# A change to a kernel

A Trainium2 kernel in raw Bass. Each change is traced through the code before it is run; then its result is given, and at the end why.

## The inputs

From the reference program:

~~~python
kernel_name = 'mk_xattn_ffn_d1_seqx_r4_e65c50'
~~~

The reference program's inputs, by name, type and shape:

~~~text
x: float32 [4, 512, 512]
fside_BxS2xS2_0: float32 [4, 512, 512]
ctx_1024: float32 [4, 512, 256]
L0_ffn_router_w: float32 [512, 8]
L0_ffn_gate_proj: float32 [8, 512, 256]
L0_ffn_up_proj: float32 [8, 512, 256]
L0_ffn_down_proj: float32 [8, 256, 512]
~~~

## The kernel

This version passes the check below. Parts that the changes do not touch are left out, as marked.

~~~python
from contextlib import ExitStack
from functools import partial
import concourse.bass as bass
from concourse import mybir
F32 = mybir.dt.float32
F16 = mybir.dt.float16
BF16 = mybir.dt.bfloat16
I32 = mybir.dt.int32
ALU = mybir.AluOpType
ACT = mybir.ActivationFunctionType
AX = mybir.AxisListType
P = 128
LN_EPS = 1e-5
EPS = 1e-6
QMAX = 127.0
ROUND = 12582912.0
X_SCALE = 256.0
# ... lines 18 to 30 stand in the diff
            "scores B", "rows 1", "scores A", "a transposed", "w2 scale row", "w2 transposed", "product 2", "x transposed",
            "w1 transposed", "w1 scale row"]
TWO_AHEAD = {
    "load x", "load w1", "load w2", "load expert 0", "high 0", "low 0", "load expert 1", "high 1", "low 1",
# ... lines 35 to 45 left out
class Signals:
    def __init__(self, nc, ctx):
        self.nc, self.ctx, self.made = nc, ctx, {}
# ... lines 49 to 52 left out
class Ring:
    def __init__(self, psum, filled, taken, batches, order, taker_orders, uses):
        self.psum, self.filled, self.taken, self.batches, self.uses = psum, filled, taken, batches, uses
        self.order = [name for name in order if name in uses]
        assert sum(uses.values()) % 2 == 0
        for other in taker_orders:
            assert [name for name in other if name in uses] == self.order
# ... lines 60 to 71 left out
        n, bank = self.before(stage, u, b)
# ... lines 73 to 75 left out
    def empty(self, eng, stage, u, b):
        n, bank = self.before(stage, u, b)
# ... lines 78 to 81 left out
def upto(b, per_batch, j=None):
    return b * per_batch + (per_batch if j is None else j + 1)
def is_first(b):
    return isinstance(b, int) and b == 0
def block_kernel(nc, x, w1, w2, router_w, gate_w, up_w, down_w, out):
    B, T, D = x.shape
    O1 = w1.shape[1]
    I = w2.shape[2]
    E, _, F = gate_w.shape
    J = T // P
    C = D // P
    IC = I // P
    FC = F // P
    NT = B * J
    N = B * T
    TOPK = 2
    TILES = (N * TOPK + E * (P - 1)) // P
# ... lines 99 to 105 stand in the diff
        def ps(name):
            return ctx.enter_context(nc.psum_tensor(name, [P, 2, 512], F32))
        sem = Signals(nc, ctx)
        gu_hi = sb("gu_hi", [P, E, C, 2 * F], F16)
        gu_lo = sb("gu_lo", [P, E, C, 2 * F], BF16)
# ... lines 111 to 117 stand in the diff
        rw = sb("rw", [P, C, E], F32)
# ... lines 119 to 131 stand in the diff
            return t[:, b] if isinstance(b, int) else t[:, bass.ds(b, 1)].squeeze(1)
        def row_of(t, b):
            return t[b] if isinstance(b, int) else t[bass.ds(b, 1)].squeeze(0)
        zeros = sb("zeros", [P, D], F32)
        part1 = ExitStack()
        def tmp(name, shape, dt):
            return part1.enter_context(nc.sbuf_tensor(name, shape, dt))
# ... lines 139 to 146 left out
        av = tmp("av", [P, J, I], F32)
        rows2 = tmp("rows2", [P, 2, I], F32)
        row_w2 = tmp("row_w2", [P, D], F32)
        aqT = tmp("aqT", [P, IC, T], BF16)
# ... lines 151 to 157 stand in the diff
        mv = tmp("mv", [P, 2, J, 2], F32)
        rstd = tmp("rstd", [P, 2, J], F32)
        shift = tmp("shift", [P, 2, J], F32)
        amax = [tmp(f"amax{k}", [P, 2, n], F32) for k, n in ((0, C), (1, IC))]
        ratio = [tmp(f"ratio{k}", [P, n], F32) for k, n in ((0, C), (1, IC))]
        smooth = [tmp(f"smooth{k}", [P, 2, n], F32) for k, n in ((0, C), (1, IC))]
        rmax = tmp("rmax", [P, 2, 2, J], F32)
        scale = tmp("scale", [P, 2, 2, J], F32)
# ... lines 166 to 172 stand in the diff
                       down_w.rearrange("e (c p) d -> e p c d", p=P))
        def staged(m):
            return stage[:, m % 3].rearrange("p (c f) -> p c f", c=C if m % 3 < 2 else FC)
        def parts(b, m):
            e = b * EPB + m // 3
            if m % 3 < 2:
                cols = slice(m % 3 * F, (m % 3 + 1) * F)
# ... lines 180 to 204 left out
        def _(sp):
            sp.dma_start(rw[:], router_w.rearrange("(c p) e -> p c e", p=P)).then_inc(sem("router_in"), 16)
            def load_x(b):
                if not is_first(b):
                    sp.wait_ge(sem("xn_ready"), upto(b, J) - J)
                sp.dma_start(x_in[:], row_of(x_dram, b)).then_inc(sem("x_in"), 16)
            def load_w1(b):
                if not is_first(b):
                    sp.wait_ge(ring_q.filled, ring_q.before("w1 transposed", C - 1, b - 1)[0] + 1)
                sp.dma_start(w1_in[:], row_of(w1_dram, b)).then_inc(sem("w1_in"), 16)
            def load_w2(b):
                if not is_first(b):
                    sp.wait_ge(ring_q.filled, ring_q.before("w2 transposed", IC - 1, b - 1)[0] + 1)
# ... lines 218 to 226 stand in the diff
                    sp.wait_ge(sem("lo_done"), upto(b, PPB, m) - 3)
                sp.dma_start(staged(m), row_of(expert_dram[m % 3], b * EPB + m // 3)).then_inc(sem(f"stage_in{m % 3}"), 16)
# ... lines 229 to 245 stand in the diff
            pool.memset(identf[:], 0.0).then_inc(sem("blank"), 1)
            pool.memset(below[:], 1.0).then_inc(sem("blank"), 1)
            pool.memset(power[:, 0], -0.5).then_inc(sem("constants"), 1)
            pool.memset(power[:, 1], 0.5).then_inc(sem("constants"), 1)
            pool.wait_ge(sem("blank"), 2)
            pool.affine_select(out=identf[:], in_=identf[:], compare_op=ALU.not_equal, fill=1.0, base=0,
                               pattern=[[-1, P]], channel_multiplier=1).then_inc(sem("constants"), 1)
# ... lines 253 to 259 stand in the diff
                hi, lo = parts(b, m)
                pool.wait_ge(sem("hi_done"), upto(b, PPB, m))
                pool.tensor_tensor(lo, staged(m), hi, ALU.subtract).then_inc(sem("lo_done"), 1)
            def root(out_ap, in_ap, which, ready, done, b):
                pool.wait_ge(ready, upto(b, 1))
                pool.tensor_tensor(out_ap, in_ap, power[:, which, 0:in_ap.shape[1]], ALU.pow).then_inc(done, 1)
            def deviation(which, b):
                root(rstd[:, which], mv[:, which, :, 1], 0, sem(f"var{which}"), sem(f"rstd{which}"), b)
            def smoothing_root(which, b):
                root(smooth[which][:, 1], ratio[which][:], 1, sem(f"ratio{which}"), sem(f"root{which}"), b)
            def smooth_w1(b):
                ring_r.emptied(pool, "rows 1", 1, b)
                for j in range(0, J, J // 2):
                    rows = w1_in[:, j:j + J // 2]
                    pool.tensor_tensor(rows, rows, spread(rows1[:, 1], [P, J // 2, D], 1), ALU.mult).then_inc(sem("ws_ready"), 1)
            def smooth_w2(b):
                ring_r.emptied(pool, "rows 2", 1, b)
                pool.tensor_tensor(w2_in[:], w2_in[:], spread(rows2[:, 1], [P, J, I], 1), ALU.mult).then_inc(sem("ds_ready"), 1)
            def residual(b):
                pool.wait_ge(sem("x_again"), 16 * upto(b, 1))
# ... lines 280 to 295 stand in the diff
            def moments(b, which, src, ready, per_batch):
                for j in range(J):
                    if j < per_batch:
                        dve.wait_ge(ready, upto(b, per_batch, j) * (16 if per_batch == 1 else 1))
                    dve.bn_stats(stats[:, which, j], src[:, j]).then_inc(sem(f"stats{which}"), 1)
                dve.wait_ge(sem(f"stats{which}"), upto(b, J))
# ... lines 302 to 317 left out
            def column_max(stage, dst, chunks, b):
                for c in range(chunks):
                    bank = ring_t.empty(dve, stage, c, b)
# ... lines 321 to 356 left out
            def product1(b):
                ring_r.emptied(dve, "w1 scale row", 0, b)
                if not is_first(b):
                    dve.wait_ge(sem("silu_done"), upto(b, 1) - 1)
                for j in range(J):
                    bank = ring_h.empty(dve, "product 1", j, b)
                    dve.scalar_tensor_tensor(out=h[:, j], in0=bank, scalar=scale[:, 0, 0, j:j + 1], in1=rows1[:, 2],
                                             op0=ALU.mult, op1=ALU.mult).then_inc(ring_h.taken, 1)
            def gate_times_up(b):
                dve.wait_ge(sem("silu_done"), upto(b, 1))
                dve.tensor_tensor(av[:], av[:], h[:, :, I:2 * I], ALU.mult).then_inc(sem("a_ready"), 1)
# ... lines 368 to 374 stand in the diff
                    bank = ring_h.empty(dve, "product 2", j, b)
                    dve.scalar_tensor_tensor(out=xn2[:, j], in0=bank, scalar=scale[:, 1, 0, j:j + 1], in1=row_w2[:],
                                             op0=ALU.mult, op1=ALU.mult).then_inc(ring_h.taken, 1)
# ... lines 378 to 394 left out
        def _(act):
            def normalise(b, which, src, dst, done):
                act.wait_ge(sem(f"shift{which}"), upto(b, 1))
                for j in range(J):
                    act.activation(dst[:, j], src[:, j], ACT.Identity, bias=shift[:, which, j:j + 1],
                                   scale=rstd[:, which, j:j + 1]).then_inc(done, 1)
# ... lines 401 to 417 left out
            def scale_up(which, side, t, cuts, done, b):
                for j in range(J):
                    if j % (J // cuts) == 0:
                        act.wait_ge(sem(f"inv{which}{side}"), upto(b, cuts, j * cuts // J))
                    ins = act.activation(t[:, j], t[:, j], ACT.Identity, bias=ROUND, scale=inv[:, which, side, j:j + 1])
                ins.then_inc(done, 1)
            def take_transposed(stage, dst, chunks, product, b):
                if not is_first(b):
                    act.wait_ge(ring_h.filled, ring_h.before(product, J - 1, b - 1)[0] + 1)
                for c in range(chunks):
                    bank = ring_q.empty(act, stage, c, b)
                    act.activation(dst[:, c], bank, ACT.Identity, bias=-ROUND).then_inc(ring_q.taken, 1)
            def high(m, b):
                hi, _ = parts(b, m)
                act.wait_ge(sem(f"stage_in{m % 3}"), 16 * upto(b, EPB, m // 3))
                act.activation(hi, staged(m), ACT.Copy).then_inc(sem("hi_done"), 1)
            def silu(b):
                if not is_first(b):
# ... lines 436 to 446 stand in the diff
                    act.activation(xn2T[:, pair, j], bank, ACT.Copy).then_inc(ring_q.taken, 1)
            def take_scores(stage, pair, b):
                bank = ring_q.empty(act, stage, 0, b)
                tile = b * J + 2 * pair
                dst = scores[:, tile:tile + 2] if isinstance(b, int) else scores[:, bass.ds(tile, 2)]
                act.activation(dst, bank[:, 0:2 * E].rearrange("p (j e) -> p j e", e=E), ACT.Copy,
                               scale=1.0 / X_SCALE).then_inc(ring_q.taken, 1)
            woven(act, ACT_ORDER,
                  {"normalise 1": normalise1, "rows 1": partial(smoothing_rows, "rows 1", (("xs_ready", 2), ("ws_ready", 2)), rows1),
# ... lines 456 to 458 left out
                   "w1 scale row": partial(scale_row, "w1 scale row", "product 1", rows1[:, 2]), "silu": silu,
                   "rows 2": partial(smoothing_rows, "rows 2", (("as_ready", 1), ("ds_ready", 1)), rows2),
                   "a up": partial(scale_up, 1, 0, av, 1, sem("aq_up")), "w2 up": partial(scale_up, 1, 1, w2_in, 1, sem("dq_up")),
# ... lines 462 to 475 stand in the diff
                for c in range(chunks):
                    bank = ring.fill(pe, stage, c, b)
                    for j in range(J):
                        ins = pe.transpose(bank[:, j * P:(j + 1) * P], src[:, j, c * P:(c + 1) * P], identf[:])
                    ins.then_inc(ring.filled, 1)
            def as_row(stage, u, b, columns):
                bank = ring_r.fill(pe, stage, u, b)
                n = columns.shape[1]
                for c in range(n):
                    ins = pe.transpose(bank[:, c * P:(c + 1) * P], columns[:, c:c + 1].to_broadcast([P, P]), identf[:])
# ... lines 486 to 493 left out
            def product(stage, lhs, rhs, sources, b):
                for source in sources:
                    ring_q.emptied(pe, source, lhs.shape[1] - 1, b)
                for j in range(J):
                    bank = ring_h.fill(pe, stage, j, b)
# ... lines 499 to 502 left out
                pe.wait_ge(sem("xn2_ready"), upto(b, J, 2 * pair + 1))
# ... lines 504 to 520 left out
            def loaded(stage, src, chunks, ready):
                def run(b):
                    pe.wait_ge(ready, 16 * upto(b, 1))
                    for c in range(chunks):
                        bank = ring_t.fill(pe, stage, c, b)
                        for j in range(J):
                            ins = pe.transpose(bank[:, j * P:(j + 1) * P], src[:, j, c * P:(c + 1) * P], identf[:])
                        ins.then_inc(ring_t.filled, 1)
                return run
            woven(pe, PE_ORDER,
                  {"w1 columns": loaded("w1 columns", w1_in, C, sem("w1_in")),
# ... lines 532 to 537 left out
                   "w2 columns": loaded("w2 columns", w2_in, IC, sem("w2_in")),
# ... lines 539 to 541 left out
                   "w2 transposed": quantised("w2 transposed", w2_in, IC, sem("dq_up")),
                   "w2 scale row": partial(scale_row, "w2 scale row", 1, 1),
                   "product 2": partial(product, "product 2", aqT, dqT, ("a transposed", "w2 transposed")),
                   "tokens A": partial(tokens, "tokens A", 0), "tokens B": partial(tokens, "tokens B", 1),
# ... lines 546 to 554 stand in the diff
        token = buf("token", [P, K, NT], F16)
        pad_row = buf("pad_row", [P, 1])
        prob = buf("prob", [P, NT, E])
        work = buf("work", [P, NT, E])
        best = buf("best", [P, K, NT])
        pick = buf("pick", [P, K, NT])
        chosen = buf("chosen", [P, K, NT, E])
        mask = buf("mask", [P, NT, E], BF16)
        total = buf("total", [P, NT])
        count = buf("count", [P, E])
# ... lines 565 to 570 left out
        slots = buf("slots", [P, K, NT * E])
        tile_of = buf("tile_of", [P, K, NT], F16)
        lane_of = buf("lane_of", [P, K, NT], F16)
# ... lines 574 to 618 stand in the diff
            iota(tile_number[:], [[1, TILES]], 0, 0)
            pool.memset(no_later[:], 1.0).then_inc(sem("ones_made"), 1)
            pool.wait_ge(sem("ones_made"), 1)
# ... lines 622 to 668 stand in the diff
            def then(ins):
                steps[0] += 1
                ins.then_inc(sem("route"), 1)
                dve.wait_ge(sem("route"), steps[0])
            shape = [P, NT, E]
            dve.wait_ge(sem("numbers"), 5)
            then(dve.tensor_reduce(total[:], scores[:], AX.X, ALU.max))
            dve.tensor_tensor(work[:], scores[:], spread(total[:], shape, 2), ALU.subtract).then_inc(sem("shifted"), 1)
# ... lines 677 to 712 left out
            for k in range(K):
                cols = slice(k * NT, (k + 1) * NT)
                dve.tensor_tensor(in_lane[:, :, cols], number[:, :, cols], spread(lane_of[:, k], [P, P, NT], 1), ALU.is_equal)
                then(dve.tensor_tensor(in_tile[:, :, cols], number[:, 0:TILES, cols], per_tile(tile_of, k), ALU.is_equal))
                dve.tensor_tensor(packed[:, 0, :, cols], in_tile[:, :, cols], per_tile(token, k), ALU.mult)
                dve.tensor_tensor(packed[:, 1, :, cols], in_tile[:, :, cols], per_tile(weight_hi, k), ALU.mult)
                dve.tensor_tensor(packed[:, 2, :, cols], in_tile[:, :, cols], per_tile(weight_lo, k), ALU.mult).then_inc(sem("packed"), 1)
# ... lines 720 to 727 stand in the diff
            dve.scalar_tensor_tensor(out=gather_at[:], in0=table[:, 0:TILES], scalar=-1.0, in1=unused[:], op0=ALU.add,
# ... lines 729 to 756 stand in the diff
            act.activation(prob[:], work[:], ACT.Exp).then_inc(sem("exp_done"), 1)
            act.wait_ge(sem("exp_done"), 1)
# ... lines 759 to 798 stand in the diff
            rank = bank_r[:, 0, 0:(NT + 1) * E].rearrange("p (t e) -> p t e", e=E)
            pe.matmul(rank[:, 0:1], below[:], mask[:, 0:1], start=True, stop=True)
            for t in range(NT):
                ins = pe.matmul(rank[:, t + 1:], onesb[:], mask[:, t:t + 1].to_broadcast([P, NT - t, E]),
# ... lines 803 to 805 left out
            ins.then_inc(sem("ranked"), 1)
            for n in range(K * NT):
                if n % NT == 0:
                    pe.wait_ge(sem("packed"), n // NT + 1)
# ... lines 810 to 877 stand in the diff
    import concourse.bacc as bacc
    from concourse.bass_utils import run_bass_kernel_spmd
    nc = bacc.Bacc("TRN2", target_bir_lowering=False, num_devices=1)
    arrays, args = {}, []
    for name in _INS:
        a = np.ascontiguousarray(inputs[name])
        arrays[f"in_{name}"] = a
        args.append(nc.dram_tensor(f"in_{name}", a.shape, mybir.dt.from_np(a.dtype), kind="ExternalInput").ap())
    B, T, D = arrays["in_x"].shape
    args.append(nc.dram_tensor("out", (B * T + P, D), F32, kind="ExternalOutput").ap())
    block_kernel(nc, *args)
    result = run_bass_kernel_spmd(nc, [arrays], core_ids=[0]).results[0]["out"]
    return result[:B * T].reshape(B, T, D)
~~~

## The check

Each version is built for the chip and then run in the instruction-level simulator with its race detector on. The run must end, and the outputs must be finite and agree with the reference within bounds. A version can fail by a data race, a semaphore race, a deadlock, NaN or inf, wrong values, a read of memory that it has not written, or a refusal by the build. The simulator fills memory that was never written with NaN and refuses most reads of bytes that still belong to an earlier tile.

## Change 1, to the kernel above

~~~diff
--- before.py
+++ after.py
@@ -18,13 +18,13 @@
 A_SCALE = 16.0
 C_SCALE = 1024.0
 SP_ORDER = ["load x", "load expert 0", "load expert 1", "load w1", "store x1", "load expert 2", "load expert 3",
-            "load expert 4", "store halves", "load expert 5", "load x again", "load w2"]
-POOL_ORDER = ["deviation 2", "deviation 1", "low 0", "low 1", "low half", "root 2", "low 2", "root 1", "smooth w2", "low 3",
+            "load expert 4", "store tokens", "load expert 5", "load x again", "load w2"]
+POOL_ORDER = ["deviation 2", "deviation 1", "low 0", "low 1", "root 2", "low 2", "root 1", "smooth w2", "low 3",
               "smooth w1", "low 4", "residual", "low 5"]
 DVE_ORDER = ["moments 2", "moments 1", "shift 2", "product 1", "w2 columns", "gate times up", "shift 1", "a columns",
              "ratio 2", "w1 columns", "smoothing 2", "x columns", "ratio 1", "smooth a", "smoothing 1", "a scales",
              "smooth x", "w2 scales", "x scales", "w1 scales", "product 2"]
-ACT_ORDER = ["high 0", "high 1", "normalise 2", "silu", "high half", "tokens B", "normalise 1", "high 2", "tokens A",
+ACT_ORDER = ["high 0", "high 1", "normalise 2", "silu", "tokens B", "normalise 1", "high 2", "tokens A",
              "rows 2", "high 3", "rows 1", "a up", "high 4", "scores B", "high 5", "scores A", "w2 up", "a transposed",
              "w2 scale row", "w2 transposed", "x up", "w1 up", "x transposed", "w1 transposed", "w1 scale row"]
 PE_ORDER = ["product 1", "w2 columns", "tokens B", "a columns", "tokens A", "w1 columns", "x columns", "rows 2",
@@ -99,7 +99,7 @@
     EPB = E // B
     PPB = 3 * EPB
     assert TILES % 2 == 1 and O1 == T == D and 2 * I == O1 and C * F == FC * D
-    halves_dram = nc.dram_tensor("token_halves", (N + P, 2 * D), F16).ap()
+    tokens_dram = nc.dram_tensor("tokens", (N + P, D), F32).ap()
     with ExitStack() as ctx:
         def sb(name, shape, dt):
             return ctx.enter_context(nc.sbuf_tensor(name, shape, dt))
@@ -111,7 +111,6 @@
         dn_hi = sb("dn_hi", [P, E, FC, D], F16)
         dn_lo = sb("dn_lo", [P, E, FC, D], BF16)
         identf = sb("identf", [P, P], F32)
-        identh = sb("identh", [P, P], F16)
         below = sb("below", [P, P], BF16)
         onesb = sb("onesb", [P, P], BF16)
         power = sb("power", [P, 2, C], F32)
@@ -119,13 +118,13 @@
         scores = sb("scores", [P, NT, E], F32)
         gather_at = sb("gather_at", [P, TILES], I32)
         slot_weight = sb("slot_weight", [P, TILES], F32)
-        gu_at = sb("gu_at", [P, TILES], I32)
-        dn_at = sb("dn_at", [P, TILES], I32)
+        expert_at = sb("expert_at", [P, TILES], I32)
+        scatter_after = sb("scatter_after", [P, TILES], I32)
         bank_t, bank_r, bank_q, bank_h = ps("bank_t"), ps("bank_r"), ps("bank_q"), ps("bank_h")
-        hold_p = sb("hold_p", [P, 1], F32)
+        hold_p = sb("hold_p", [P, TILES], F32)
         hold_v = sb("hold_v", [P, 1], F32)
-        def hold(pool):
-            pool.tensor_tensor(hold_p[:], identf[:, 0:1], identf[:, 0:1], ALU.add)
+        def hold(pool, i):
+            pool.tensor_tensor(hold_p[:, i:i + 1], identf[:, 0:1], identf[:, 0:1], ALU.add)
         def spread(ap, shape, axis):
             return ap.unsqueeze(axis).to_broadcast(shape)
         def at(t, b):
@@ -151,7 +150,6 @@
         dqT = tmp("dqT", [P, IC, D], BF16)
         x1 = tmp("x1", [P, J, D], F32)
         xn2 = tmp("xn2", [P, J, D], F32)
-        halves = tmp("halves", [P, J, 2, D], F16)
         xn2T = tmp("xn2T", [P, 2, 2, D], F32)
         stage = tmp("stage", [P, 3, C * F], F32)
         stats = tmp("stats", [P, 2, J, 6], F32)
@@ -166,7 +164,7 @@
         inv = tmp("inv", [P, 2, 2, J], F32)
         x_dram = x.rearrange("b (p j) d -> b p j d", j=J)
         out_dram = out[0:N].rearrange("(b p j) d -> b p j d", b=B, j=J)
-        halves_out = halves_dram[0:N].rearrange("(b p j) d -> b p (j d)", b=B, j=J)
+        tokens_out = tokens_dram[0:N].rearrange("(b p j) d -> b p j d", b=B, j=J)
         w1_dram = w1.rearrange("b (j p) d -> b p j d", p=P)
         w2_dram = w2.rearrange("b (j p) i -> b p j i", p=P)
         expert_dram = (gate_w.rearrange("e (c p) f -> e p c f", p=P), up_w.rearrange("e (c p) f -> e p c f", p=P),
@@ -218,9 +216,7 @@
                 sp.dma_start(w2_in[:], row_of(w2_dram, b)).then_inc(sem("w2_in"), 16)
             def load_x_again(b):
                 if not is_first(b):
-                    stored = 16 * (upto(b, 1) - 1)
-                    sp.wait_ge(sem("x1_stored"), stored)
-                    sp.wait_ge(sem("halves_stored"), stored)
+                    sp.wait_ge(sem("x1_stored"), 16 * (upto(b, 1) - 1))
                 sp.dma_start(x1[:], row_of(x_dram, b)).then_inc(sem("x_again"), 16)
             def load_expert(m, b):
                 if not (is_first(b) and m < 3):
@@ -229,17 +225,15 @@
             def store_x1(b):
                 sp.wait_ge(sem("x1_ready"), upto(b, J))
                 sp.dma_start(row_of(out_dram, b), x1[:]).then_inc(sem("x1_stored"), 16)
-            def store_halves(b):
-                sp.wait_ge(sem("hi_half"), upto(b, 1))
-                sp.wait_ge(sem("lo_half"), upto(b, 1))
-                sp.dma_start(row_of(halves_out, b), halves[:].rearrange("p j k d -> p (j k d)")).then_inc(sem("halves_stored"), 16)
+            def store_tokens(b):
+                sp.wait_ge(sem("xn2_ready"), upto(b, J))
+                sp.dma_start(row_of(tokens_out, b), xn2[:]).then_inc(sem("tokens_stored"), 16)
             woven(sp, SP_ORDER,
                   {"load x": load_x, "load w1": load_w1, "load w2": load_w2, "load x again": load_x_again,
-                   "store x1": store_x1, "store halves": store_halves,
+                   "store x1": store_x1, "store tokens": store_tokens,
                    **{f"load expert {m}": partial(load_expert, m) for m in range(PPB)}})
             sp.wait_ge(sem("zeroed"), 1)
-            sp.dma_start(out[N:N + P], zeros[:]).then_inc(sem("pad_stored"), 16)
-            sp.dma_start(halves_dram[N:N + P], zeros[:].bitcast(F16)).then_inc(sem("pad_stored"), 16)
+            sp.dma_start(tokens_dram[N:N + P], zeros[:]).then_inc(sem("pad_stored"), 16)
             sp.wait_ge(sem("router_in"), 16)
         @block.gpsimd
         def _(pool):
@@ -253,7 +247,6 @@
             pool.affine_select(out=below[:], in_=below[:], compare_op=ALU.is_gt, fill=0.0, base=0,
                                pattern=[[1, P]], channel_multiplier=-1).then_inc(sem("constants"), 1)
             pool.wait_ge(sem("constants"), 4)
-            pool.tensor_copy(identh[:], identf[:]).then_inc(sem("idents"), 1)
             pool.memset(onesb[:], 1.0).then_inc(sem("constants"), 1)
             pool.memset(zeros[:], 0.0).then_inc(sem("zeroed"), 1)
             def low(m, b):
@@ -280,16 +273,10 @@
                 for j in range(J):
                     ring_h.emptied(pool, "product 2", j, b)
                     pool.tensor_tensor(x1[:, j], x1[:, j], xn2[:, j], ALU.add).then_inc(sem("x1_ready"), 1)
-            def low_half(b):
-                pool.wait_ge(sem("xn2_ready"), upto(b, J))
-                pool.wait_ge(sem("hi_half"), upto(b, 1))
-                if not is_first(b):
-                    pool.wait_ge(sem("halves_stored"), 16 * (upto(b, 1) - 1))
-                pool.tensor_tensor(halves[:, :, 1], xn2[:], halves[:, :, 0], ALU.subtract).then_inc(sem("lo_half"), 1)
             woven(pool, POOL_ORDER,
                   {"deviation 1": partial(deviation, 0), "root 1": partial(smoothing_root, 0), "smooth w1": smooth_w1,
                    "root 2": partial(smoothing_root, 1), "smooth w2": smooth_w2, "residual": residual,
-                   "deviation 2": partial(deviation, 1), "low half": low_half,
+                   "deviation 2": partial(deviation, 1),
                    **{f"low {m}": partial(low, m) for m in range(PPB)}})
         @block.vector
         def _(dve):
@@ -368,7 +355,7 @@
             def product2(b):
                 ring_r.emptied(dve, "w2 scale row", 0, b)
                 if not is_first(b):
-                    dve.wait_ge(sem("lo_half"), upto(b, 1) - 1)
+                    dve.wait_ge(sem("tokens_stored"), 16 * (upto(b, 1) - 1))
                     ring_q.emptied(dve, "tokens A", 1, b - 1)
                     ring_q.emptied(dve, "tokens B", 1, b - 1)
                 for j in range(J):
@@ -436,11 +423,6 @@
                     act.wait_ge(ring_q.filled, ring_q.before("a transposed", IC - 1, b - 1)[0] + 1)
                 ring_h.emptied(act, "product 1", J - 1, b)
                 act.activation(av[:], h[:, :, 0:I], ACT.Silu).then_inc(sem("silu_done"), 1)
-            def high_half(b):
-                act.wait_ge(sem("xn2_ready"), upto(b, J))
-                if not is_first(b):
-                    act.wait_ge(sem("halves_stored"), 16 * (upto(b, 1) - 1))
-                act.activation(halves[:, :, 0], xn2[:], ACT.Copy).then_inc(sem("hi_half"), 1)
             def take_tokens(stage, pair, b):
                 for j in range(2):
                     bank = ring_q.empty(act, stage, j, b)
@@ -462,14 +444,13 @@
                    "a transposed": partial(take_transposed, "a transposed", aqT, IC, "product 2"),
                    "w2 transposed": partial(take_transposed, "w2 transposed", dqT, IC, "product 2"),
                    "w2 scale row": partial(scale_row, "w2 scale row", "product 2", row_w2[:]),
-                   "normalise 2": lambda b: normalise(b, 1, x1, xn2, sem("xn2_ready")), "high half": high_half,
+                   "normalise 2": lambda b: normalise(b, 1, x1, xn2, sem("xn2_ready")),
                    "tokens A": partial(take_tokens, "tokens A", 0), "tokens B": partial(take_tokens, "tokens B", 1),
                    "scores A": partial(take_scores, "scores A", 0), "scores B": partial(take_scores, "scores B", 1),
                    **{f"high {m}": partial(high, m) for m in range(PPB)}})
         @block.tensor
         def _(pe):
             pe.wait_ge(sem("constants"), 4)
-            pe.wait_ge(sem("idents"), 1)
             pe.wait_ge(sem("router_in"), 16)
             def transposed(ring, stage, src, chunks, ready, per_batch, b):
                 pe.wait_ge(ready, upto(b, per_batch))
@@ -546,9 +527,9 @@
                    "scores A": partial(router, "scores A", 0, "tokens A"), "scores B": partial(router, "scores B", 1, "tokens B")})
         part1.close()
         K = TOPK
+        XG = 4
         def buf(name, shape, dt=F32):
             return ctx.enter_context(nc.sbuf_tensor(name, shape, dt))
-        number = buf("number", [P, P, K * NT], F16)
         tile_number = buf("tile_number", [P, TILES])
         no_later = buf("no_later", [P, E, E])
         preference = buf("preference", [P, E])
@@ -574,45 +555,32 @@
         weight = buf("weight", [P, K, NT])
         weight_hi = buf("weight_hi", [P, K, NT], F16)
         weight_lo = buf("weight_lo", [P, K, NT], F16)
-        in_lane = buf("in_lane", [P, P, K * NT], F16)
-        in_tile = buf("in_tile", [P, TILES, K * NT], F16)
-        packed = buf("packed", [P, 3, TILES, K * NT], F16)
         expert_of = buf("expert_of", [P, TILES])
         ended = buf("ended", [P, TILES, E])
         unused = buf("unused", [P, TILES])
         table = buf("table", [P, 3 * TILES])
-        gather_idx = [buf(f"gather_idx{k}", [P, 1], I32) for k in range(2)]
-        scatter_idx = [buf(f"scatter_idx{k}", [P, 1], I32) for k in range(2)]
-        xg = [buf(f"xg{k}", [P, 2 * D], F16) for k in range(2)]
+        earlier = buf("earlier", [P, TILES, E])
+        first_tile = buf("first_tile", [P, TILES])
+        xg = buf("xg", [P, XG, D])
         xT = [buf(f"xT{k}", [P, 2, C, P], F16) for k in range(2)]
         gated = [buf(f"gated{k}", [P, F]) for k in range(2)]
-        act_hl = [buf(f"act_hl{k}", [P, 2, F], F16) for k in range(2)]
         aT = [buf(f"aT{k}", [P, 2, FC, P], F16) for k in range(2)]
-        y = [buf(f"y{k}", [P, D]) for k in range(2)]
+        with ExitStack() as sorting:
+            number = sorting.enter_context(nc.sbuf_tensor("number", [P, P, K * NT], F16))
+            in_lane = sorting.enter_context(nc.sbuf_tensor("in_lane", [P, P, K * NT], F16))
+            in_tile = sorting.enter_context(nc.sbuf_tensor("in_tile", [P, TILES, K * NT], F16))
+            packed = sorting.enter_context(nc.sbuf_tensor("packed", [P, 3, TILES, K * NT], F16))
+        y = buf("y", [P, TILES, D])
         bank_x, bank_gu, bank_a, bank_y = bank_t, bank_r, bank_q, bank_h
         gu_hi_at, gu_lo_at = (t[:].rearrange("p e c f -> p (e c f)") for t in (gu_hi, gu_lo))
         dn_hi_at, dn_lo_at = (t[:].rearrange("p e c d -> p (e c d)") for t in (dn_hi, dn_lo))
-        LAST = TILES - 1
-        class Tile:
-            def __init__(self, m, k):
-                self.parity, self.half, self.i = k % 2, m + k // 2, 2 * m + k
-                self.number = self.i if isinstance(self.i, int) else None
-            def column(self, t):
-                return t[:, self.i:self.i + 1] if self.number is not None else t[:, bass.ds(self.i, 1)]
-        def over_tiles(eng, step):
-            for k in range(3):
-                step(0, k)
-            with eng.Fori(1, (TILES - 3) // 2) as m:
-                step(m, 1)
-                step(m, 2)
-            step(0, TILES - 2)
-            step(0, TILES - 1)
         block = ctx.enter_context(nc.Block())
         @block.gpsimd
         def _(pool):
             def iota(t, pattern, base, step):
                 pool.iota(t, pattern, base=base, channel_multiplier=step,
                           allow_small_or_imprecise_dtypes=True).then_inc(sem("numbers"), 1)
+            pool.dma_start(out[N:N + P], zeros[:]).then_inc(sem("added"), 16)
             iota(preference[:], [[-1, E]], E, 0)
             iota(token[:].rearrange("p k (b j) -> p k b j", b=B), [[0, K], [T, B], [1, J]], 1, J)
             iota(pad_row[:], [[0, 1]], N + 1, 1)
@@ -622,47 +590,31 @@
             pool.affine_select(out=no_later[:], in_=no_later[:], compare_op=ALU.is_ge, fill=0.0, base=0,
                                pattern=[[1, E], [-1, E]], channel_multiplier=0).then_inc(sem("numbers"), 1)
             iota(number[:], [[1, P], [0, K * NT]], 0, 0)
-            def gather(m, k):
-                t = Tile(m, k)
-                if not (t.number is not None and t.number < 2):
-                    pool.wait_ge(sem("x_filled"), t.i - 1)
-                pool.tensor_copy(gather_idx[t.parity][:], t.column(gather_at)).then_inc(sem("gather_idx"), 1)
-                pool.wait_ge(sem("gather_idx"), t.i + 1)
-                hold(pool)
-                pool.indirect_dma_start(out=xg[t.parity][:], out_offset=None, in_=halves_dram,
-                                        in_offset=bass.IndirectOffsetOnAxis(ap=gather_idx[t.parity][:, 0:1], axis=0)
-                                        ).then_inc(sem(f"gathered{t.parity}"), 16)
-            def scatter(m, k):
-                t = Tile(m, k)
-                pool.tensor_copy(scatter_idx[t.parity][:], t.column(gather_at)).then_inc(sem("scatter_idx"), 1)
-                pool.wait_ge(sem("scatter_idx"), t.i + 1)
-                pool.wait_ge(sem("y_taken"), t.i + 1)
-                if t.number != 0:
-                    pool.wait_ge(sem("added"), 16 * t.i)
-                hold(pool)
-                pool.indirect_dma_start(out=out, out_offset=bass.IndirectOffsetOnAxis(ap=scatter_idx[t.parity][:, 0:1], axis=0),
-                                        in_=y[t.parity][:], in_offset=None, compute_op=ALU.add).then_inc(sem("added"), 16)
+            def gather(i):
+                if i >= XG:
+                    pool.wait_ge(sem("x_filled"), i - XG + 1)
+                pool.indirect_dma_start(out=xg[:, i % XG], out_offset=None, in_=tokens_dram,
+                                        in_offset=bass.IndirectOffsetOnAxis(ap=gather_at[:, i:i + 1], axis=0)
+                                        ).then_inc(sem(f"gathered{i % XG}"), 16)
+            def scatter(i):
+                before = pool.value_load(scatter_after[0:1, i:i + 1], min_val=16, max_val=16 * (TILES + 1))
+                pool.wait_ge(sem("added"), before)
+                hold(pool, i)
+                pool.wait_ge(sem("y_taken"), i + 1)
+                pool.indirect_dma_start(out=out, out_offset=bass.IndirectOffsetOnAxis(ap=gather_at[:, i:i + 1], axis=0),
+                                        in_=y[:, i], in_offset=None, compute_op=ALU.add).then_inc(sem("added"), 16)
             pool.wait_ge(sem("gather_ready"), 1)
-            pool.wait_ge(sem("pad_stored"), 32)
+            pool.wait_ge(sem("pad_stored"), 16)
+            pool.wait_ge(sem("tokens_stored"), 16 * B)
+            for i in range(XG):
+                gather(i)
             pool.wait_ge(sem("x1_stored"), 16 * B)
-            pool.wait_ge(sem("halves_stored"), 16 * B)
-            for k in range(3):
-                gather(0, k)
-            def step(m, k):
-                t = Tile(m, k)
-                if t.number is None or t.number + 3 < TILES:
-                    gather(m, k + 3)
-                if t.number != 0:
-                    scatter(m, k - 1)
-            for k in range(3):
-                step(0, k)
-            with pool.Fori(1, (TILES - 5) // 2) as m:
-                step(m, 1)
-                step(m, 2)
-            for k in range(TILES - 4, TILES):
-                step(0, k)
-            scatter(0, LAST)
-            pool.wait_ge(sem("added"), 16 * TILES)
+            pool.wait_ge(sem("scatter_after"), 1)
+            for i in range(TILES):
+                if i + XG < TILES:
+                    gather(i + XG)
+                scatter(i)
+            pool.wait_ge(sem("added"), 16 * (TILES + 1))
         @block.vector
         def _(dve):
             steps = [0]
@@ -720,8 +672,10 @@
             then(dve.tensor_tensor(ended[:], spread(ends[:], [P, TILES, E], 1), spread(tile_number[:], [P, TILES, E], 2), ALU.is_le))
             then(dve.tensor_reduce(expert_of[:], ended[:], AX.X, ALU.add))
             then(dve.tensor_scalar(expert_of[:], expert_of[:], float(E - 1), None, ALU.min))
-            dve.tensor_scalar(gu_at[:], expert_of[:], float(C * 2 * F), None, ALU.mult).then_inc(sem("experts_known"), 1)
-            dve.tensor_scalar(dn_at[:], expert_of[:], float(FC * D), None, ALU.mult).then_inc(sem("experts_known"), 1)
+            dve.tensor_copy(expert_at[:], expert_of[:]).then_inc(sem("experts_known"), 1)
+            then(dve.tensor_tensor(earlier[:], ended[:], spread(count[:], [P, TILES, E], 1), ALU.mult))
+            then(dve.tensor_reduce(first_tile[:], earlier[:], AX.X, ALU.add))
+            dve.tensor_scalar(scatter_after[:], first_tile[:], 16.0, 16.0, ALU.mult, ALU.add).then_inc(sem("scatter_after"), 1)
             dve.wait_ge(sem("sorted"), 1)
             then(dve.tensor_copy(table[:], bank_y[:, 0, 0:3 * TILES]))
             then(dve.tensor_scalar(unused[:], table[:, 0:TILES], 0.0, pad_row[:, 0:1], ALU.is_equal, ALU.mult))
@@ -729,28 +683,30 @@
                                      op1=ALU.add).then_inc(sem("gather_ready"), 1)
             then(dve.tensor_tensor(slot_weight[:], table[:, TILES:2 * TILES], table[:, 2 * TILES:], ALU.add))
             dve.tensor_scalar(slot_weight[:], slot_weight[:], 1.0 / (C_SCALE * A_SCALE), None, ALU.mult).then_inc(sem("weights_ready"), 1)
-            def take_x(m, k):
-                t = Tile(m, k)
-                dve.wait_ge(sem("x_filled"), t.i + 1)
-                if not (t.number is not None and t.number < 2):
-                    dve.wait_ge(sem("gu_filled"), t.i - 1)
-                dve.tensor_copy(xT[t.parity][:].rearrange("p h c t -> p (h c t)"),
-                                bank_x[:, t.parity].bitcast(F16)).then_inc(sem("x_taken"), 1)
-            def activate(m, k):
-                t = Tile(m, k)
-                dve.wait_ge(sem("gated"), t.i + 1)
-                dve.scalar_tensor_tensor(out=gated[t.parity][:], in0=bank_gu[:, t.parity, F:2 * F], scalar=A_SCALE / X_SCALE,
-                                         in1=gated[t.parity][:], op0=ALU.mult, op1=ALU.mult).then_inc(sem("gu_taken"), 1)
-                dve.wait_ge(sem("act_hi"), t.i + 1)
-                dve.tensor_tensor(act_hl[t.parity][:, 1], gated[t.parity][:], act_hl[t.parity][:, 0],
-                                  ALU.subtract).then_inc(sem("act_lo"), 1)
-            def step(m, k):
-                t = Tile(m, k)
-                if t.number is None or t.number < LAST:
-                    take_x(m, k + 1)
-                activate(m, k)
-            take_x(0, 0)
-            over_tiles(dve, step)
+            def x_low(i):
+                dve.wait_ge(sem("x_high"), i + 1)
+                if i >= 2:
+                    dve.wait_ge(sem("gu_filled"), i - 1)
+                dve.tensor_tensor(xT[i % 2][:, 1].rearrange("p c t -> p (c t)"), bank_x[:, i % 2],
+                                  xT[i % 2][:, 0].rearrange("p c t -> p (c t)"), ALU.subtract).then_inc(sem("x_low"), 1)
+            def a_low(i):
+                dve.wait_ge(sem("a_high"), i + 1)
+                if i >= 2:
+                    dve.wait_ge(sem("y_filled"), i - 1)
+                dve.tensor_tensor(aT[i % 2][:, 1].rearrange("p c t -> p (c t)"), bank_a[:, i % 2, 0:F],
+                                  aT[i % 2][:, 0].rearrange("p c t -> p (c t)"), ALU.subtract).then_inc(sem("a_low"), 1)
+            def up_times_gate(i):
+                dve.wait_ge(sem("gate_done"), i + 1)
+                dve.scalar_tensor_tensor(out=gated[i % 2][:], in0=bank_gu[:, i % 2, F:2 * F], scalar=A_SCALE / X_SCALE,
+                                         in1=gated[i % 2][:], op0=ALU.mult, op1=ALU.mult).then_inc(sem("gu_taken"), 1)
+            x_low(0)
+            for i in range(TILES):
+                if i + 1 < TILES:
+                    x_low(i + 1)
+                if i >= 1:
+                    a_low(i - 1)
+                up_times_gate(i)
+            a_low(TILES - 1)
         @block.scalar
         def _(act):
             act.wait_ge(sem("shifted"), 1)
@@ -759,40 +715,36 @@
             act.activation(gated[0][:, 0:1], identf[:, 0:1], ACT.Silu).then_inc(sem("warmed"), 1)
             act.wait_ge(sem("warmed"), 1)
             act.wait_ge(sem("weights_ready"), 1)
-            def gate(m, k):
-                t = Tile(m, k)
-                act.wait_ge(sem("gu_filled"), t.i + 1)
-                if not (t.number is not None and t.number < 2):
-                    act.wait_ge(sem("act_lo"), t.i - 1)
-                act.activation(gated[t.parity][:], bank_gu[:, t.parity, 0:F], ACT.Silu, scale=1.0 / X_SCALE).then_inc(sem("gated"), 1)
-                act.wait_ge(sem("gu_taken"), t.i + 1)
-                if not (t.number is not None and t.number < 2):
-                    act.wait_ge(sem("a_filled"), t.i - 1)
-                act.activation(act_hl[t.parity][:, 0], gated[t.parity][:], ACT.Copy).then_inc(sem("act_hi"), 1)
-            def take_a(m, k):
-                t = Tile(m, k)
-                act.wait_ge(sem("a_filled"), t.i + 1)
-                if not (t.number is not None and t.number < 2):
-                    act.wait_ge(sem("y_filled"), t.i - 1)
-                act.activation(aT[t.parity][:].rearrange("p h c t -> p (h c t)"),
-                               bank_a[:, t.parity, 0:FC * P].bitcast(F16), ACT.Copy).then_inc(sem("a_taken"), 1)
-            def take_y(m, k):
-                t = Tile(m, k)
-                act.wait_ge(sem("y_filled"), t.i + 1)
-                if not (t.number is not None and t.number < 2):
-                    act.wait_ge(sem("added"), 16 * (t.i - 1))
-                act.activation(y[t.parity][:], bank_y[:, t.parity], ACT.Identity,
-                               scale=t.column(slot_weight)).then_inc(sem("y_taken"), 1)
-            def step(m, k):
-                t = Tile(m, k)
-                if t.number != 0:
-                    take_a(m, k - 1)
-                gate(m, k)
-                if t.number != 0:
-                    take_y(m, k - 1)
-            over_tiles(act, step)
-            take_a(0, LAST)
-            take_y(0, LAST)
+            def x_high(i):
+                act.wait_ge(sem("x_filled"), i + 1)
+                if i >= 2:
+                    act.wait_ge(sem("gu_filled"), i - 1)
+                act.activation(xT[i % 2][:, 0].rearrange("p c t -> p (c t)"), bank_x[:, i % 2], ACT.Copy).then_inc(sem("x_high"), 1)
+            def gate(i):
+                act.wait_ge(sem("gu_filled"), i + 1)
+                if i >= 2:
+                    act.wait_ge(sem("a_filled"), i - 1)
+                act.activation(gated[i % 2][:], bank_gu[:, i % 2, 0:F], ACT.Silu, scale=1.0 / X_SCALE).then_inc(sem("gate_done"), 1)
+            def a_high(i):
+                act.wait_ge(sem("a_filled"), i + 1)
+                if i >= 2:
+                    act.wait_ge(sem("y_filled"), i - 1)
+                act.activation(aT[i % 2][:, 0].rearrange("p c t -> p (c t)"), bank_a[:, i % 2, 0:F], ACT.Copy).then_inc(sem("a_high"), 1)
+            def take_y(i):
+                act.wait_ge(sem("y_filled"), i + 1)
+                act.activation(y[:, i], bank_y[:, i % 2], ACT.Identity, scale=slot_weight[:, i:i + 1]).then_inc(sem("y_taken"), 1)
+            x_high(0)
+            for i in range(TILES):
+                if i >= 2:
+                    take_y(i - 2)
+                if i + 1 < TILES:
+                    x_high(i + 1)
+                if i >= 1:
+                    a_high(i - 1)
+                gate(i)
+            take_y(TILES - 2)
+            a_high(TILES - 1)
+            take_y(TILES - 1)
         @block.tensor
         def _(pe):
             pe.wait_ge(sem("mask_ready"), 1)
@@ -810,68 +762,61 @@
                 ins = pe.matmul(bank_y[:, 0, 0:3 * TILES], in_lane[:, :, n], packed[:, :, :, n],
                                 start=(n == 0), stop=(n == K * NT - 1))
             ins.then_inc(sem("sorted"), 1)
-            pe.wait_ge(sem("experts_known"), 2)
-            pe.wait_ge(sem("weights_ready"), 1)
-            def transpose_x(m, k):
-                t = Tile(m, k)
-                pe.wait_ge(sem(f"gathered{t.parity}"), 16 * (t.half + 1))
-                if not (t.number is not None and t.number < 2):
-                    pe.wait_ge(sem("x_taken"), t.i - 1)
-                bank = bank_x[:, t.parity].bitcast(F16)
-                for n in range(2 * C):
-                    ins = pe.transpose(bank[:, n * P:(n + 1) * P], xg[t.parity][:, n * P:(n + 1) * P], identh[:])
+            pe.wait_ge(sem("experts_known"), 1)
+            def transpose_x(i):
+                pe.wait_ge(sem(f"gathered{i % XG}"), 16 * (i // XG + 1))
+                if i >= 2:
+                    pe.wait_ge(sem("x_low"), i - 1)
+                for c in range(C):
+                    ins = pe.transpose(bank_x[:, i % 2, c * P:(c + 1) * P], xg[:, i % XG, c * P:(c + 1) * P], identf[:])
                 ins.then_inc(sem("x_filled"), 1)
-            def gate_up(m, k, offset, chunks):
-                t = Tile(m, k)
+            def gate_up(i, expert, chunks):
                 if chunks[0] == 0:
-                    pe.wait_ge(sem("x_taken"), t.i + 1)
-                    if not (t.number is not None and t.number < 2):
-                        pe.wait_ge(sem("gu_taken"), t.i - 1)
+                    pe.wait_ge(sem("x_low"), i + 1)
+                    if i >= 2:
+                        pe.wait_ge(sem("gu_taken"), i - 1)
                 for c in chunks:
-                    cols = bass.ds(offset + c * 2 * F, 2 * F)
-                    for n, (lhs, rhs) in enumerate(((0, gu_hi_at), (0, gu_lo_at), (1, gu_hi_at))):
-                        ins = pe.matmul(bank_gu[:, t.parity], xT[t.parity][:, lhs, c], rhs[:, cols],
+                    cols = bass.ds(expert * (C * 2 * F) + c * 2 * F, 2 * F)
+                    for n, (part, rhs) in enumerate(((0, gu_hi_at), (0, gu_lo_at), (1, gu_hi_at))):
+                        ins = pe.matmul(bank_gu[:, i % 2], xT[i % 2][:, part, c], rhs[:, cols],
                                         start=(c == 0 and n == 0), stop=(c == C - 1 and n == 2))
                 if chunks[-1] == C - 1:
                     ins.then_inc(sem("gu_filled"), 1)
-            def transpose_a(m, k):
-                t = Tile(m, k)
-                pe.wait_ge(sem("act_lo"), t.i + 1)
-                if not (t.number is not None and t.number < 2):
-                    pe.wait_ge(sem("a_taken"), t.i - 1)
-                bank = bank_a[:, t.parity].bitcast(F16)
-                for n in range(2 * FC):
-                    ins = pe.transpose(bank[:, n * P:(n + 1) * P], act_hl[t.parity][:, n // FC, n % FC * P:(n % FC + 1) * P], identh[:])
+            def transpose_a(i):
+                pe.wait_ge(sem("gu_taken"), i + 1)
+                if i >= 2:
+                    pe.wait_ge(sem("a_low"), i - 1)
+                for c in range(FC):
+                    ins = pe.transpose(bank_a[:, i % 2, c * P:(c + 1) * P], gated[i % 2][:, c * P:(c + 1) * P], identf[:])
                 ins.then_inc(sem("a_filled"), 1)
-            def down(m, k, offset):
-                t = Tile(m, k)
-                pe.wait_ge(sem("a_taken"), t.i + 1)
-                if not (t.number is not None and t.number < 2):
-                    pe.wait_ge(sem("y_taken"), t.i - 1)
+            def down(i, expert):
+                pe.wait_ge(sem("a_low"), i + 1)
+                if i >= 2:
+                    pe.wait_ge(sem("y_taken"), i - 1)
                 for c in range(FC):
-                    cols = bass.ds(offset + c * D, D)
-                    for n, (lhs, rhs) in enumerate(((0, dn_hi_at), (0, dn_lo_at), (1, dn_hi_at))):
-                        ins = pe.matmul(bank_y[:, t.parity], aT[t.parity][:, lhs, c], rhs[:, cols],
+                    cols = bass.ds(expert * (FC * D) + c * D, D)
+                    for n, (part, rhs) in enumerate(((0, dn_hi_at), (0, dn_lo_at), (1, dn_hi_at))):
+                        ins = pe.matmul(bank_y[:, i % 2], aT[i % 2][:, part, c], rhs[:, cols],
                                         start=(c == 0 and n == 0), stop=(c == FC - 1 and n == 2))
                 ins.then_inc(sem("y_filled"), 1)
-            def down_at(m, k):
-                return pe.value_load(Tile(m, k).column(dn_at)[0:1], min_val=0, max_val=(E - 1) * FC * D)
-            def step(m, k):
-                t = Tile(m, k)
-                if t.number is None or t.number < LAST:
-                    transpose_x(m, k + 1)
-                offset = pe.value_load(t.column(gu_at)[0:1], min_val=0, max_val=(E - 1) * C * 2 * F)
-                gate_up(m, k, offset, range(0, C // 2))
-                if t.number != 0:
-                    down_offset = down_at(m, k - 1)
-                    transpose_a(m, k - 1)
-                gate_up(m, k, offset, range(C // 2, C))
-                if t.number != 0:
-                    down(m, k - 1, down_offset)
-            transpose_x(0, 0)
-            over_tiles(pe, step)
-            transpose_a(0, LAST)
-            down(0, LAST, down_at(0, LAST))
+            def expert_of_tile(i):
+                return pe.value_load(expert_at[0:1, i:i + 1], min_val=0, max_val=E - 1)
+            expert, next_expert, last_expert = expert_of_tile(0), None, None
+            transpose_x(0)
+            for i in range(TILES):
+                if i + 1 < TILES:
+                    transpose_x(i + 1)
+                gate_up(i, expert, range(0, C // 2))
+                if i >= 1:
+                    transpose_a(i - 1)
+                gate_up(i, expert, range(C // 2, C))
+                if i + 1 < TILES:
+                    next_expert = expert_of_tile(i + 1)
+                if i >= 1:
+                    down(i - 1, last_expert)
+                last_expert, expert = expert, next_expert
+            transpose_a(TILES - 1)
+            down(TILES - 1, last_expert)
 _INS = ["x", "fside_BxS2xS2_0", "ctx_1024", "L0_ffn_router_w", "L0_ffn_gate_proj", "L0_ffn_up_proj", "L0_ffn_down_proj"]
 def kernel(**inputs):
     import numpy as np
~~~

### Trace

1. Hunks in order.
   - Orders: "store halves" becomes "store tokens"; "low half" and "high half" go.
   - `tokens_dram` (N+P, D) F32 replaces `token_halves`. `identh` goes, `expert_at` and `scatter_after` arrive, `hold_p` widens to TILES.
   - `halves` goes. `load_x_again` loses a wait, and `product2` waits on `tokens_stored`.
   - SP pads only `tokens_dram`. PE loses `idents`.
   - Part 2 buffers: `earlier`, `first_tile`, `xg` with 4 slots, `y` with TILES slots. The four sorting buffers move to a scope closed before `y`.
   - Pool: `out` padding on `added`, unrolled gather and scatter with a loaded threshold.
   - DVE, ACT and PE: unrolled stages, fp32 transposes, high part on ACT and low part on DVE.

2. Sizes. Pairs 0 and 1 of two tiles suggest J=4, so T=D=512, C=4, I=256. The full bank `bank_gu` is 2F=512 wide, so F=256 and FC=2. Six parts per batch give EPB=2. The weights cost 12288 bytes per expert, so E=8, B=4 is the size that fits. Then N=2048, NT=16, TILES=(4096+1016)//128=39, which is odd as asserted.

3. Does it fit?
   - Persistent: 98304 + 512 + 256 + 256 + 32 + 128 + 512 + 5·156 + 4 + 2048 = 102832.
   - Part 2 printed buffers up to `first_tile`: 8008. Then `xg` 8192, `xT` 4096, `gated` 2048, `aT` 2048, `y` 79872. Part 2 is 104264.
   - Sum 207096 of about 212,800 bytes, leaving about 5,700 for the buffers of lines 565 to 570, which are left out. Buffers shaped like `count` or `work` (32 to 512 bytes) fit.
   - The sorting set is 8192+8192+2496+7488=26368, under `y`.

4. Is `x1` overwritten early now that `load_x_again` no longer waits on `halves_stored`? The reader is "normalise 2". SP runs `store_tokens`, with `sp.wait_ge(sem("xn2_ready"), upto(b, J))`, in the slot where `store_halves` stood. The old wait on the same queue proves that slot precedes this load. The wait in `store_tokens` closes it.

5. Is `xn2` overwritten under its store? `product2` has `dve.wait_ge(sem("tokens_stored"), 16 * (upto(b, 1) - 1))`, all bytes of batch b-1, plus both token rings emptied. SP reaches that store after "load expert 4", which waits for low part 1, early on Pool. No cycle is visible; the weaving code is left out.

6. Memory reuse after `part1.close()`. The last token store may still read `xn2` when part 2 starts. The exact offset depends on left-out lines 139 to 146. If `xn2` lies under later slots of `y`, `take_y` there follows gathers that follow `pool.wait_ge(sem("tokens_stored"), 16 * B)`. The printed lines do not show a collision.

7. Aliasing of `y` with `number`, `in_lane`, `packed`. The last reader is PE's sorting matmul, which increments `sorted`; DVE waits on it, then increments `gather_ready`; Pool gathers; PE transposes; ACT writes `y` after `y_filled`. The chain is complete. Use of the handles after their scope closes depends on the builder and is not shown to be refused.

8. Pipeline, trips 0, 1, a middle i, and 38.
   - `transpose_x(i)` writes bank i%2 after `x_low` >= i-1. `x_high(i)` reads it, then `x_low(i)` after `x_high` >= i+1, so ACT and DVE never share that bank in time.
   - `gate(i)` then `up_times_gate(i)` follow each other through `gate_done`; PE returns after `gu_taken`.
   - `gated` slot: `gate(i)` waits `a_filled` >= i-1. `aT`: both halves wait `y_filled` >= i-1. `bank_y`: `down(i)` waits `y_taken` >= i-1.
   - At trip i, PE's `down(i-1)` needs `a_low(i-1)`, from `a_high(i-1)`, from `transpose_a(i-1)` earlier in the same trip. `take_y(i-2)` needs the previous trip's `down`. No cycle; at the end `a_high(38)` precedes `take_y(38)`.

9. Operands. Four fp32 transposes of 128 columns fill one 2 KiB bank. The DVE subtracts have one PSUM input and write F16 to SBUF. Both are legal under the Trainium skill's PSUM rules. `identh` has no remaining user in printed lines.

10. Gathers. `gather(i)` for i>=4 waits `x_filled` >= i-3, so tile i-4 has left slot i%4. `gathered{i % 4}` is awaited at 16·(i//4+1), with one DMA in flight per semaphore. `scatter(i)` waits on tile i, whose pipeline needs tile i+2, and `gather(i+4)` is already issued. No deadlock.

11. Threshold. `scatter_after` = 16·`first_tile`+16, where `first_tile` sums `count` over ended experts. The bound `16 * (TILES + 1)` implies counts of tiles; the lines setting `count` are left out. For an expert beginning at tile f, its first scatter waits 16·(f+1): the padding DMA plus all f scatters issued so far. Every increment then issued is needed, so no mix of partial increments meets it.

12. Which scatters may overlap? Those with equal `first_tile`. Inside one expert a token appears once, and only its final tile has pad lanes, so rows differ. What about tiles past the last used one? They have every `ended` equal to 1, so `first_tile` is the total of used tiles, the same for all of them.

13. Run the tail. With about half a tile of waste per expert, roughly 36 tiles are used and 36, 37, 38 are empty. Each has table entry 0 in every lane, so `unused` is `pad_row` = N+1+p and `gather_at` is -1+N+1+p = N+p. All three scatter to `out` rows N to N+127 with threshold 16·37. `scatter(37)` passes once scatter 35 has landed; neither its `y_taken` wait nor any other waits for scatter 36. The old `pool.wait_ge(sem("added"), 16 * t.i)` did.

14. Does the one Pool queue order them? The Trainium skill's DMA page says two DMAs on one queue are not ordered, and that an accumulating DMA beside another access of the same bytes must wait for the earlier one's semaphore. The three accumulates read and write the same pad rows unordered. Their values are zero weights times finite products, and the host drops these rows, so no wrong value reaches the result; the fault is the race itself. It needs at least two empty tiles, which is likely for 39 tiles over 8 experts.

15. Weighing. Buffers, banks and queues close by the lines above. What remains is unordered accumulates to the pad rows by the empty tail tiles. The forecast is a data race on `out`; the doubt is whether the drawn routing leaves two empty tiles and whether the detector resolves indirect rows.

Verdict before the run: it fails with a data race (chance of passing: 45 in 100).

### Result

The version failed with a data race.

~~~text
RaceCondition: Single-core race (core 0)
READ(out) without proper synchronization with prior op WRITE(out) that updates added to 608, but this READ only waited on added >= 592. Both are SDMA packets (numbered per (queue, engine) ring, over the whole run, in the order their producers registered them): prior is packet #76 on SWDGE queue 0 (qPoolDynamic) engine 0; current is packet #77 on SWDGE queue 0 (qPoolDynamic) engine 0: same ring (engine 0), but no packet from #76 up to (not including) #77 carries DMB, and a bit on the later packet itself orders nothing before it. Remedy: DMB on the earlier packet (or one between them) if the pro [cut]
Prior Instruction I-3005 :  PL DMACopy out=[dt.float32@out_set:[[512, 2176], [1, 512]]] in=[dt.float32@y_set+18432:[[19968, 128], [1, 512]], dt.int32@gather_at_set+36:[[39, 128], [1, 1]], R[Pool_last_index_3003]] queue=qPoolDynamic mode=Copy oob_is_err=True cce_op=AluOpType.add single_packet=False ant_dge_precooked=False  update:S[added]+=16
Current Instruction I-3020 :  PL DMACopy out=[dt.float32@out_set:[[512, 2176], [1, 512]]] in=[dt.float32@y_set+18944:[[19968, 128], [1, 512]], dt.int32@gather_at_set+37:[[39, 128], [1, 1]], R[Pool_last_index_3018]] queue=qPoolDynamic mode=Copy oob_is_err=True cce_op=AluOpType.add single_packet=False ant_dge_precooked=False  update:S[added]+=16
~~~

## Trying a fix

Step 13 found this fault: `y_set+18432` and `y_set+18944` are scatters 36 and 37. The prior one brings `added` to 608 = 16·38, while the current one waited for 592 = 16·37. Empty tiles need the threshold 16·(i+1); `first_tile` gives them all the same one.

~~~diff
--- before.py
+++ after.py
@@ -676,4 +676,6 @@
             then(dve.tensor_tensor(earlier[:], ended[:], spread(count[:], [P, TILES, E], 1), ALU.mult))
             then(dve.tensor_reduce(first_tile[:], earlier[:], AX.X, ALU.add))
+            then(dve.tensor_tensor(unused[:], ended[:, :, E - 1], tile_number[:], ALU.mult))
+            then(dve.tensor_tensor(first_tile[:], first_tile[:], unused[:], ALU.max))
             dve.tensor_scalar(scatter_after[:], first_tile[:], 16.0, 16.0, ALU.mult, ALU.add).then_inc(sem("scatter_after"), 1)
             dve.wait_ge(sem("sorted"), 1)
~~~

For an empty tile i, `ended` of the last expert is 1, so the maximum gives i and the wait is 16·(i+1), exactly the increments issued before it. Used tiles keep their thresholds and overlap. `unused` is free until its later full write, so no space is added, and 624 stays below the load bound of 640. The remaining risk is a second fault hidden behind the first one. Chance of passing: 88 in 100.

The patched version passed the check.

The pass bears out that the shared threshold of the empty tiles was the reported race. That `ended` is 1 for them rests on `ends`, from left-out lines, and the pass fits it. The patch cures the fault: all their scatters add to the same pad rows, so each needs every earlier one. It gives up only the overlap among empty tiles; no other printed place needs mending. The patched version was not run on a chip.

## Why change 1 failed

The message names two packets of one ring with nothing that orders the later read after the earlier write. The Trainium skill's DMA page gives the rule: a read or a write that follows an earlier DMA's write is not ordered by a shared queue or engine, and an accumulate beside another access of the same bytes has to wait for the earlier one's semaphore. Before the change each scatter waited for all earlier ones, with no padding DMA counted on `added`. On a chip additions to pad rows could be lost (not run), but `result[:B * T]` drops those rows, so the returned result is unharmed.

The trace in hindsight. The forecast of a data race was right. Steps 12 to 14 decided it, and they hold. Step 13's "roughly 36 tiles" was an estimate, and the message fits it. Step 2's N, D and TILES are borne out by the message: 2176 is 2048+128 rows and 19968 is 39·512. The space sum recounts to 207096 of about 212,800 bytes, and the version built, which settles step 3's doubt over the left-out buffers and step 7's over handles used after their scope closes. Steps 5, 6 and 11 rested partly on left-out lines (weaving, buffer offsets, `count`); the patched version passed, so no fault in them was hidden behind the race. The doubt whether the detector resolves indirect rows is likely settled too: the pair reported is at the empty tail, and used tiles of one expert still share a threshold in the patched version.

To carry over. When a total order over accumulating scatters is relaxed to an order per group, list every row each group writes, padding rows of empty tiles included: two accumulates that no wait orders must name different rows, since one queue does not hold the later one's read or write until the earlier one's write has landed.
